# A change to a kernel

A Trainium2 kernel in raw Bass. Each change is traced through the code before it is run; then its result is given, and at the end why.

## The inputs

From the reference program:

~~~python
kernel_name = 'mk_adaln_d1_jaxref_r8_b6ec93'
~~~

The reference program's inputs, by name, type and shape:

~~~text
L0_attn_x: float32 [1, 2048, 128]
L0_attn_Wq: float32 [128, 1024]
L0_attn_bq: float32 [1024]
L0_attn_Wk: float32 [128, 256]
L0_attn_bk: float32 [256]
L0_attn_Wv: float32 [128, 256]
L0_attn_bv: float32 [256]
L0_attn_Wo: float32 [1024, 128]
L0_attn_bo: float32 [128]
L0_ffn_gate: float32 [128, 8]
L0_ffn_experts_w1: float32 [8, 128, 512]
L0_ffn_experts_w2: float32 [8, 512, 128]
L0_ffn_experts_w3: float32 [8, 128, 512]
L0_c: float32 [1, 128]
L0_wmod: float32 [128, 768]
~~~

## The kernel

This version passes the check below. Parts that the changes do not touch are left out, as marked.

~~~python
from contextlib import ExitStack
import numpy as np
import concourse.bass as bass
from concourse import mybir
ALU = mybir.AluOpType
ACT = mybir.ActivationFunctionType
AX = mybir.AxisListType
F32 = mybir.dt.float32
F32R = mybir.dt.float32r
BF16 = mybir.dt.bfloat16
P = 128
BANK = 512
HEAD = 64
HALF = HEAD // 2
LN_EPS = 1e-5
GATE_FLOOR = 0.25
MASKED = -1e30
ROPE_BASE = 10000.0
def rotary_tables(tokens):
    inv_freq = (1.0 / np.float32(ROPE_BASE) ** (np.arange(0, HEAD, 2, dtype=np.float32) / np.float32(HEAD)))
    angle = np.arange(tokens, dtype=np.float32)[:, None] * inv_freq.astype(np.float32)[None, :]
    cos, sin = np.cos(angle).astype(np.float32), np.sin(angle).astype(np.float32)
    return cos, np.concatenate([-sin, sin], 1)
def constants(tokens):
    cos, sin = rotary_tables(tokens)
    row, col = np.arange(P)[:, None], np.arange(P)[None, :]
    return {
        "k_cos": cos,
        "k_sin": sin,
        "k_ident": np.eye(P, dtype=np.float32),
        "k_causal": np.stack([np.where(col <= row, 0.0, MASKED), np.where(row <= col, 0.0, MASKED)], 1)
        .astype(np.float32),
    }
def block_kernel(nc, x_in, Wq, bq, Wk, bk, Wv, bv, Wo, bo, gate, w1, w2, w3, c, wmod,
                 cos, sin, ident_in, causal_in, out):
    T, E = x_in.shape[1], x_in.shape[2]
    GROUPS = Wk.shape[1] // HEAD
    QH = Wq.shape[1] // HEAD // GROUPS
    PAIRS = QH // 2
    TILES = T // P
    QK = (QH + 1) * HEAD
    QKV = QK + HEAD
    NX, INNER = w1.shape[0], w1.shape[2]
    IT = INNER // P
    SLOT_TILES = 2 * TILES + NX - 1
    SLOT_QUADS, Y_ROWS = 3, 8
    ROW = E + 4
    W_FIRST, W_STEP, FIRST, TOKEN = range(E, ROW)
    Y_SPACE = 3 * T + SLOT_TILES * P
    TB = BANK // P
    SCORE_BANKS, RING_BANKS, KEY_SLOTS = 2, 4, 5
    CHUNKS = TILES // TB
    SCALE = float(HEAD) ** -0.5
    assert E == P and SCALE == 0.125 and QH == 4
    PAIR_STEPS = range(CHUNKS * PAIRS)
    N_J = CHUNKS * PAIRS
    def weight(x):
        if x[0] in ("s", "max"):
            _, J, m, t, b = x if x[0] == "max" else (x[0], x[1], x[4], x[3], x[2])
            part = 1.0 if b < J % N_J // PAIRS else ((t + 1) if x[0] == "max" else (TB - t)) / TB
            return part * (3.78 if x[0] == "max" else 2.0)
        if x[0] == "gap":
            return x[1]
        return {"pv": 2.1, "qmax": 1.5, "proj": 3.0, "low": 3.0, "qk": 3.5, "poolsum": 0.01, "maxed": 0.25,
                "diagsum": 3.3, "quadsum": 0.01, "sum": 2.8, "rowsum": 12.6, "norm": 2.8, "modulation": 0.0,
                "out": 8.0}[x[0]]
    def maxima(J, m):
        return [("max", J, m, t, b) for t in range(TB) for b in range(J % N_J // PAIRS + 1)] + [("maxed", J, m)]
    def max_steps(J):
        first, second = maxima(J, 0), maxima(J, 1)
        return first + second[:3] + [("qmax", J, 0)] + second[3:]
    def parts(ch):
        i = ch * TB
        return [("proj", i), ("proj", i + 1), ("low", i), ("proj", i + 2), ("low", i + 1), ("proj", i + 3),
                ("low", i + 2), ("low", i + 3)]
    def turned(ch):
        return [("qk", ch * TB + t) for t in range(TB)]
    def tail_steps(J):
        steps = [("sum", J, m, piece) for m in range(2) for piece in range(3)]
        steps += [("rowsum", J), ("norm", J)]
        return steps + ([("out", J // PAIRS)] if J % PAIRS == PAIRS - 1 else [])
    def diag_steps(J):
        if J // PAIRS == CHUNKS - 1:
            return [("diagsum", J, m, part) for m in range(2) for part in range(2)]
        return [("poolsum", J, m, J // PAIRS) for m in range(2)]
    main = []
    starts, pending = [], []
    for J in PAIR_STEPS:
        starts.append(len(main))
        for q in range(J // PAIRS + 1):
            for r in range(TB):
                main += [("s", J, q, r, 0), ("s", J, q, r, 1)]
                if q < J // PAIRS and r % 2 == 0:
                    main.append(("gap", 2.1 * len(pending)))
                else:
                    main += pending
                    pending = []
                if r == (1 if q < J // PAIRS else 0) and q > 1:
                    if q < CHUNKS - 1:
                        main += [("poolsum", J, m, q - 1) for m in range(2)]
                    else:
                        main += [("quadsum", J, m, part) for m in range(2) for part in range(4)]
                pending.append(("pv", J, q, r))
    starts.append(len(main))
    before = np.cumsum([0.0] + [weight(x) for x in main])
    begin = [float(before[k]) for k in starts]
    begin += [begin[-1] + x for x in begin[1:3]]
    paired = [k for k in range(1, len(main)) if main[k][0] == main[k - 1][0] == "pv"]
    for k in paired:
        before[k] = before[k - 1]
    def place(items, lo, hi):
        at = [begin[int(x)] + (x % 1) * (begin[int(x) + 1] - begin[int(x)]) for x in (lo, hi)]
        ends = np.cumsum([weight(x) for x in items])
        return [(at[0] + (at[1] - at[0]) * float(end - weight(x) / 2) / float(ends[-1]), x)
                for x, end in zip(items, ends)]
    def merge(*placed):
        return [x for _, x in sorted((y for items in placed for y in items), key=lambda y: y[0])]
    end = N_J
    side = [
        place(maxima(2, 0), 0.5, 1.25),
        place([("qmax", 2, 0)] + maxima(2, 1), 1.27, 1.8),
        place(parts(2), 0.6, 2.59), place(turned(2), 2.59, 3.05), place(parts(3), 3.23, 4.08),
        place(turned(3), 3.84, 4.87),
        place(max_steps(3), 2.01, 2.95), place(max_steps(4), 2.82, 3.88), place(max_steps(5), 4.02, 4.88),
        place(max_steps(6), 4.89, 5.72), place(max_steps(7), 5.77, 6.8),
        place(diag_steps(5), 6.05, 6.1), place(tail_steps(5), 6.22, 6.84),
        place(diag_steps(6) + tail_steps(6), 7.0, 7.48),
    ] + [place([("qmax", J, 1)], J - 0.03, J - 0.02) for J in range(2, N_J)]\
      + [place(diag_steps(J), J + 1.02, J + 1.1) for J in range(5)]\
      + [place(tail_steps(J), J + 1.36, J + 2.02) for J in range(5)]
    next_group = [
        place(parts(CHUNKS), 5.1, 6.0), place(turned(CHUNKS), 6.1, 6.3), place(parts(CHUNKS + 1), 7.0, 7.8),
        place(maxima(end, 0) + maxima(end, 1), 6.85, 7.4), place(maxima(end + 1, 0) + maxima(end + 1, 1), 7.4, 7.9),
        place([("qmax", end, m) for m in range(2)], 7.9, 7.97),
        place([("qmax", end + 1, m) for m in range(2)], 8.02, 8.3),
        place(turned(CHUNKS + 1), 8.05, 8.5),
        place(diag_steps(7), 8.03, 8.4), place(tail_steps(7), 8.45, 9.3),
    ]
    last_pair = [place(diag_steps(7), 8.01, 8.38), place(tail_steps(7), 8.4, 9.0)]
    def group_order(*more):
        return [y for items in ([(float(b), x) for b, x in zip(before, main) if x[0] != "gap"], [(begin[end], x) for x in pending],
                                *side, *more) for y in items]
    def of_group(order, g):
        per_group = {"proj": TILES, "low": TILES, "qk": TILES, "out": CHUNKS}
        return [x if x[0] == "modulation" else (x[0], x[1] + g * per_group.get(x[0], N_J)) + x[2:] for x in order]
    lead_in = []
    maxima_first = max_steps(end) + [("qmax", end, 1)] + max_steps(end + 1) + [("qmax", end + 1, 1)]
    for k in range(2 * TB + 2):
        i = TILES + k
        lead_in += [("proj", i)] * (k < 2 * TB) + [("low", i - 1)] * (0 < k <= 2 * TB) + [("qk", i - 2)] * (k > 1)
        if k % 2 and k // 2 in range(1, 4):
            lead_in.append(("modulation", k // 2 - 1))
        if k > TB + 1:
            n = len(maxima_first) // TB if k < 2 * TB + 1 else len(maxima_first)
            lead_in += maxima_first[:n]
            maxima_first = maxima_first[n:]
    steps = of_group(lead_in, -1)
    placed = []
    for g in range(GROUPS):
        order = group_order(*(next_group if g < GROUPS - 1 else last_pair))
        at = [(p + g * begin[end], x) for (p, _), x in zip(order, of_group([x for _, x in order], g))]
        placed.append(at)
    steps += merge(*placed)
    class Counts:
        def __init__(self, order):
            self.order = order
            self.at = {}
            number = {}
            for x in order:
                self.at[x] = number.setdefault(x[0], 0)
                number[x[0]] += 1
            self.number = number
            self.slot_at, self.engine_of = {}, []
            for x in order:
                for key, engine in {
                    "proj": [(x, "dve")], "qk": [(("q",) + x[1:], "act"), (("k",) + x[1:], "act")],
                    "max": [(x, "dve")], "qmax": [(x, "act")], "rowsum": [(x, "dve")],
                    "out": [(x, "dve")],
                }.get(x[0], []):
                    self.slot_at[key] = len(self.engine_of)
                    self.engine_of.append(engine)
            self.vector_links = sum((x[0] == "maxed" and x[1] % N_J >= PAIRS)
                                    + (x[0] == "sum" and x[1] % N_J not in range(PAIRS) and x[3] == 1)
                                    + 2 * (x[0] == "rowsum")
                                    for x in order)
        def emptied(self, key):
            n = self.slot_at[key]
            return self.engine_of[n], self.engine_of[:n + 1].count(self.engine_of[n])
    def local(J):
        return J % N_J // PAIRS
    QUADS = 7
    quad_of, quad_owner = {}, []
    for x in steps:
        if x[0] == "s" and x[3] == 0:
            _, J, q, _, m = x
            if q < local(J) or q == 0:
                quad_of[J, m, q] = len(quad_owner)
                quad_owner.append((J, m, q))
    def acc_quad(J, m):
        return quad_of[J, m, max(local(J) - 1, 0)] % QUADS
    with ExitStack() as ctx:
        def sb(name, shape, dt=F32):
            return ctx.enter_context(nc.sbuf_tensor(name, shape, dt))
        def sem(name):
            return ctx.enter_context(nc.semaphore(name))
        PS = ctx.enter_context(nc.psum_tensor("PS", [P, 8, BANK], F32))
        SCORES, RING, AV = 0, 2, 6
        ident = sb("ident", [P, P])
        ident16 = sb("ident16", [P, P], BF16)
        causal16 = sb("causal16", [P, 2, P], BF16)
        cos_sb = sb("cos_sb", [P, TILES, HALF])
        sin_sb = sb("sin_sb", [P, TILES, HEAD])
        wqkv = sb("wqkv", [P, GROUPS, QKV])
        bqkv = sb("bqkv", [P, GROUPS, QKV])
        wo_sb = sb("wo_sb", [P, GROUPS, PAIRS, E])
        c_sb = sb("c_sb", [P, 1])
        ones = sb("ones", [P, HEAD])
        gate_sb = sb("gate_sb", [P, NX])
        modcol = sb("modcol", [P, 4])
        gates = sb("gates", [P, 2, E])
        XA = sb("XA", [P, TILES, E])
        hT = sb("hT", [P, TILES, P])
        stats = sb("stats", [P, TILES, 6])
        moments = sb("moments", [P, TILES, 2])
        rstd = sb("rstd", [P, TILES])
        qkv_sb = sb("qkv_sb", [P, 2, QK])
        rot_cos = sb("rot_cos", [P, QK])
        rot_sin = sb("rot_sin", [P, QK])
        rotated = sb("rotated", [P, 2, QK])
        QT_W, QMT_W, KT_W = 2 * QH * BANK, QH * BANK, 2 * KEY_SLOTS * BANK
        QMAX_W, QS_W, KS_W = 2 * TB * QH * P, TB * QH * 2 * HEAD, TB * 2 * P
        rounded = sb("rounded", [P, QT_W + QMT_W + KT_W + QMAX_W + QS_W + KS_W], F32R)
        area = {}
        at = 0
        for name, words in (("QT", QT_W), ("QMT", QMT_W), ("KT", KT_W), ("q_max", QMAX_W), ("q_split", QS_W),
                            ("k_split", KS_W)):
            area[name] = rounded[:, at:at + words]
            at += words
        QT = area["QT"].rearrange("p (c h n) -> p c h n", c=2, h=QH)
        QMT = area["QMT"].rearrange("p (h n) -> p h n", h=QH)
        KT = area["KT"].rearrange("p (a n) -> p a n", a=2)
        q_max = area["q_max"].rearrange("p (c t h n) -> p c t h n", c=2, t=TB, h=QH)
        q_split = area["q_split"].rearrange("p (t h a n) -> p t h a n", t=TB, h=QH, a=2)
        k_split = area["k_split"].rearrange("p (t a n) -> p t a n", t=TB, a=2)
        def key_at(tile):
            return tile // TB % KEY_SLOTS * BANK + tile % TB * P
        V = sb("V", [P, TILES + 2 * TB, HEAD])
        def values(i):
            g, t = divmod(i, TILES)
            return t + TILES if t < 2 * TB and g % 2 else t
        part_max = sb("part_max", [P, TB, CHUNKS])
        sum_cols = sb("sum_cols", [P, BANK])
        inv_cols = sb("inv_cols", [P, BANK // 32])
        inv_rows = sb("inv_rows", [P, BANK])
        attnT = sb("attnT", [P, PAIRS, BANK])
        full = sb("full", [P, QUADS, TB, BANK])
        diag = sb("diag", [P, 2, TB, BANK])
        X = full[:, 0].rearrange("p a b -> p (a b)").rearrange("p (i e) -> p i e", e=E)
        rows = full[:].rearrange("p q a b -> p (q a b)")[:, 0:TILES * ROW].rearrange("p (i e) -> p i e", e=ROW)
        normed = [full[:, 3].rearrange("p a b -> p (a b)").rearrange("p (i e) -> p i e", e=E), rows[:, :, 0:E]]
        wmod_sb = full[:, 1].rearrange("p a b -> p (a b)")[:, 0:6 * E]
        causal = full[:, 2, 0, 0:2 * P].rearrange("p (a b) -> p a b", b=P)
        silu_c, bo_sb, gate_bo = (full[:, 2, 1, n * P:(n + 1) * P] for n in range(3))
        gate_abs, gate_sign = (full[:, 2, 2, n * 2 * E:(n + 1) * 2 * E].rearrange("p (a b) -> p a b", b=E)
                               for n in range(2))
        flat = full[:].rearrange("p q a b -> p (q a b)")
        BLANK_QUAD = 4
        blank = flat[:, BLANK_QUAD * TB * BANK:BLANK_QUAD * TB * BANK + SLOT_TILES * ROW].rearrange("p (k e) -> p k e", e=ROW)
        flat_at = [TILES * ROW]
        def part_of_flat(words):
            at = flat_at[0]
            flat_at[0] += words
            assert flat_at[0] <= QUADS * TB * BANK
            return flat[:, at:at + words]
        raw_flat = part_of_flat(NX * 2 * INNER)
        raw = raw_flat.rearrange("p (x a n) -> p x a n", x=NX, a=2)
        returned = raw_flat[:, 0:2 * TILES * E].rearrange("p (c t e) -> p c t e", c=2, e=E)
        slots = part_of_flat(SLOT_QUADS * TB * ROW).rearrange("p (k e) -> p k e", e=ROW)
        hT_flat = part_of_flat(2 * BANK)
        hT_full = hT_flat.rearrange("p (b n) -> p b n", b=2)
        beats = hT_flat.rearrange("p (t a b) -> p t a b", a=NX, b=NX)
        silu_g = part_of_flat(2 * INNER).rearrange("p (b n) -> p b n", b=2)
        w2_sb = diag[:].rearrange("p m r n -> p (m r n)").rearrange("p (x t e) -> p x t e", x=NX, t=IT)
        parts_of = rounded[:, 0:NX * 4 * INNER].rearrange("p (x w a n) -> p x w a n", x=NX, w=2, a=2)
        h_parts = rounded[:, NX * 4 * INNER:NX * 4 * INNER + 4 * BANK].rearrange("p (b a n) -> p b a n", b=2, a=2)
        h_flat = hT[:].rearrange("p t n -> p (t n)")
        hidden = h_flat[:, 0:2 * INNER].rearrange("p (b n) -> p b n", b=2)
        hidden_T = h_flat[:, 2 * INNER:4 * INNER].rearrange("p (b t n) -> p b t n", b=2, t=IT)
        y_rows = attnT[:].rearrange("p j n -> p (j n)").rearrange("p (k e) -> p k e", e=E)
        spare = wqkv[:].rearrange("p g n -> p (g n)")
        spare_at = [0]
        def small(*shape):
            words = int(np.prod(shape))
            view = spare[:, spare_at[0]:spare_at[0] + words]
            spare_at[0] += words
            assert spare_at[0] <= GROUPS * QKV
            names = "abc"[:len(shape)]
            if len(shape) == 1:
                return view
            return view.rearrange("p (%s) -> p %s" % (" ".join(names), " ".join(names)),
                                  **{k: v for k, v in zip(names[1:], shape[1:])})
# ... lines 302 to 317 left out
        sent = nc.dram_tensor("sent", [SLOT_TILES * P, ROW], F32)
        made = nc.dram_tensor("made", [Y_SPACE, E], F32)
# ... lines 320 to 353 left out
        POOL_OPS = 4
# ... lines 355 to 357 left out
        ROUTER = 4 if out_bank != 4 else 5
        COUNTS = 6
        NORM_BANKS = ((0, 1, 2, 3), (SCORES, SCORES + 1, AV, AV + 1))
        NORM_PASSES = [(0, range(CHUNKS)), (1, range(CHUNKS - 1)), (1, range(CHUNKS - 1, CHUNKS))]
        def tiles_of(chunks):
            return slice(chunks[0] * TB, (chunks[-1] + 1) * TB)
        QUADS_OF_SLOTS = -(-SLOT_TILES // TB)
        def quad_tiles(n):
            return range(n * TB, min((n + 1) * TB, SLOT_TILES))
# ... lines 367 to 386 left out
            def fetch(k):
                tiles = quad_tiles(k)
                at = k % SLOT_QUADS * TB
                sp.dma_start(slots[:, at:at + len(tiles), :],
                             sent.ap()[tiles[0] * P:(tiles[-1] + 1) * P].rearrange("(k p) e -> p k e", p=P))\
                  .then_inc(fetched[k % SLOT_QUADS], 16)
# ... lines 393 to 413 left out
        def _(pool):
            chain = [0]
            def link(ins):
                chain[0] += 1
                ins.then_inc(pool_chain, 1)
                return chain[0]
# ... lines 420 to 432 left out
            def walk():
                for x in n.order:
                    if x[0] == "proj":
                        rotary(x)
                    elif x[0] == "poolsum":
# ... lines 438 to 450 left out
                        if ch:
                            pool.wait_ge(pv_done, n.at["pv", J, ch - 1, TB - 1] + 1)
                            for r in range(TB):
                                last = nc.gpsimd.tensor_tensor(acc[:, r, r * P:BANK], acc[:, r, r * P:BANK],
                                                               diag[:, m, r, r * P:BANK], ALU.add)
                        else:
                            for r in range(0, TB, 2):
                                last = nc.gpsimd.tensor_tensor(acc[:, r // 2, r * P:BANK], diag[:, m, r, r * P:BANK],
# ... lines 459 to 495 left out
            def split_rows(q):
                width = len(quad_tiles(q)) * P
                pool.wait_ge(x_rounded, q + 1)
                nc.gpsimd.tensor_tensor(h_parts[:, q % 2, 1, 0:width], hT_full[:, q % 2, 0:width],
                                        h_parts[:, q % 2, 0, 0:width].bitcast(F32), ALU.subtract).then_inc(x_split, 1)
            def send_back(k):
                pool.wait_ge(y_copied, k + 1)
                pool.wait_ge(back_ready, k // TB + 1)
                nc.gpsimd.indirect_dma_start(made.ap(), bass.IndirectOffsetOnAxis(ap=back_to[:, k:k + 1], axis=0),
                                             y_rows[:, k % Y_ROWS, :], None).then_inc(written[k % Y_ROWS], 16)
            split_rows(0)
            for k in range(SLOT_TILES):
                if k >= 2:
                    send_back(k - 2)
                if k % TB == 1 and k // TB + 1 < QUADS_OF_SLOTS:
                    split_rows(k // TB + 1)
            send_back(SLOT_TILES - 2)
            send_back(SLOT_TILES - 1)
        @block.scalar
        def _(act):
# ... lines 516 to 523 left out
            def norm(part):
                k, chunks = NORM_PASSES[part]
                act.wait_ge(var_ready, part + 1)
                nc.scalar.activation(rstd[:, tiles_of(chunks)], moments[:, tiles_of(chunks), 1], ACT.Sqrt)\
                  .then_inc(std_ready, 1)
                if k == 0:
                    act.wait_ge(modcol_ready, 1)
                for r in chunks:
                    act.wait_ge(norm_transposed, k * CHUNKS + r + 1)
                    nc.scalar.activation(hT[:, r * TB:(r + 1) * TB, :].rearrange("p a b -> p (a b)"), PS[:, NORM_BANKS[k][r], :],
                                         ACT.Identity, bias=modcol[:, 2 * k:2 * k + 1],
                                         scale=modcol[:, 2 * k + 1:2 * k + 2]).then_inc(hT_ready, 1)
            norm(0)
            def ring_to(dst, key, width, shape=None):
                slot = n.slot_at[key]
                act.wait_ge(ring_filled, slot + 1)
                src = PS[:, RING + slot % RING_BANKS, 0:width]
                if shape:
                    src = src.rearrange("p (a b) -> p a b", a=shape)
                nc.scalar.activation(dst, src, ACT.Copy).then_inc(ring_act, 1)
            def exps(x):
# ... lines 545 to 547 left out
                if q < ch:
                    k = quad_of[J, m, q]
                    if r == 0 and k >= QUADS:
                        oJ, om, oq = quad_owner[k - QUADS]
                        if oq >= local(oJ) - 1:
                            act.wait_ge(ring_filled, n.slot_at["rowsum", oJ] + 1)
                        else:
                            if ("poolsum", oJ, om, oq + 1) in n.at:
                                act.wait_ge(pool_added, n.at["poolsum", oJ, om, oq + 1] + 1)
                            else:
                                act.wait_ge(quad_added, n.at["quadsum", oJ, om, TB - 1] // TB + 1)
                    if r == 0 and k == BLANK_QUAD:
                        act.wait_ge(cleared, 16)
                    act.wait_ge(scores_ready, n.at[x] + 1)
                    nc.scalar.activation(full[:, k % QUADS, r, :], PS[:, bank, :], ACT.Exp).then_inc(probs_ready, 1)
                else:
                    if r == 0 and J > 0:
                        act.wait_ge(pv_done, n.at["pv", J - 1, local(J - 1), TB - 1] + 1)
                        if ("poolsum", J - 1, m, local(J - 1)) in n.at:
                            act.wait_ge(pool_added, n.at["poolsum", J - 1, m, local(J - 1)] + 1)
                        else:
                            act.wait_ge(diag_added, n.at["diagsum", J - 1, m, 1] // 2 + 1)
                    act.wait_ge(scores_ready, n.at[x] + 1)
                    nc.scalar.activation(diag[:, m, r, r * P:BANK], PS[:, bank, r * P:BANK], ACT.Exp)\
                      .then_inc(probs_ready, 1)
            def round_parts(x):
                b, ch = x[1] % TB, x[1] // TB
                act.wait_ge(rotated_ready, n.at[x] + 1)
                if ("k", x[1] - TB) in n.slot_at:
                    act.wait_ge(ring_filled, n.slot_at["k", x[1] - TB] + 1)
                q = rotated[:, b % 2, 0:QH * HEAD].rearrange("p (h n) -> p h n", n=HEAD)
                k = rotated[:, b % 2, QH * HEAD:QK].unsqueeze(1).broadcast_to([P, 2, HEAD])
                nc.scalar.copy(q_split[:, b, :, 0, :], q)
                nc.scalar.copy(k_split[:, b, 0, :].rearrange("p (a n) -> p a n", a=2), k).then_inc(parts_ready, 1)
                nc.scalar.copy(q_max[:, ch % 2, b, :, 0:HEAD], q).then_inc(q_max_ready, 1)
# ... lines 583 to 604 left out
            def turned_rows(q):
                width = len(quad_tiles(q)) * P
                act.wait_ge(x_turned, q + 1)
                if q >= 2:
                    act.wait_ge(x_split, q - 1)
                    act.wait_ge(gu_filled, (q - 1) * TB)
                nc.scalar.activation(hT_full[:, q % 2, 0:width], PS[:, 7, 0:width], ACT.Identity,
                                     bias=modcol[:, 2:3], scale=modcol[:, 3:4]).then_inc(x_scaled, 1)
                nc.scalar.activation(h_parts[:, q % 2, 0, 0:width], PS[:, 7, 0:width], ACT.Identity,
                                     bias=modcol[:, 2:3], scale=modcol[:, 3:4]).then_inc(x_rounded, 1)
            def y_out(k):
                act.wait_ge(y_filled, k + 1)
                if k >= Y_ROWS:
                    act.wait_ge(written[k % Y_ROWS], k // Y_ROWS * 16)
                act.wait_ge(back_ready, k // TB + 1)
                nc.scalar.activation(y_rows[:, k % Y_ROWS, :], PS[:, 5 + k % 2, 0:E], ACT.Copy,
                                     scale=weight_of[:, k:k + 1]).then_inc(y_copied, 1)
            turned_rows(0)
            for k in range(SLOT_TILES):
# ... lines 624 to 627 left out
                if k >= 2:
                    y_out(k - 2)
                if k % TB == 1 and k // TB + 1 < QUADS_OF_SLOTS:
                    turned_rows(k // TB + 1)
            for k in range(SLOT_TILES - 2, SLOT_TILES):
                y_out(k)
        @block.vector
        def _(dve):
            chain = [0]
            def link(ins):
                chain[0] += 1
                ins.then_inc(dve_chain, 1)
                dve.wait_ge(dve_chain, chain[0])
            def tile_stats(source, tiles):
                for i in tiles:
                    last = nc.vector.bn_stats(stats[:, i, :], source[:, i, :])
                link(last)
                for i in tiles:
                    last = nc.vector.bn_aggr(moments[:, i, :], stats[:, i, :])
                link(last)
            def norm_scale(part):
                t = tiles_of(NORM_PASSES[part][1])
                nc.vector.tensor_scalar(moments[:, t, 1], moments[:, t, 1], LN_EPS, None, ALU.add)\
                  .then_inc(var_ready, 1)
                dve.wait_ge(std_ready, part + 1)
                link(nc.vector.reciprocal(rstd[:, t], rstd[:, t]))
            def normalise(source, to, part):
                for r in NORM_PASSES[part][1]:
                    for i in range(r * TB, (r + 1) * TB):
                        last = nc.vector.tensor_scalar(to[:, i, :], source[:, i, :], moments[:, i, 0:1],
                                                       rstd[:, i:i + 1], ALU.subtract, ALU.mult)
                    last.then_inc(norm_ready, 1)
            def modulation(part):
# ... lines 661 to 672 left out
                elif part == 1:
                    nc.vector.tensor_tensor(XA[:], X[:], gate_bo[:].unsqueeze(1).broadcast_to([P, TILES, E]), ALU.add)
                else:
                    for g in range(GROUPS):
                        last = nc.vector.tensor_tensor(wo_sb[:, g], wo_sb[:, g],
# ... lines 678 to 696 left out
            def vlink(ins):
                vlinks[0] += 1
                ins.then_inc(vector_chain, 1)
                dve.wait_ge(vector_chain, vlinks[0])
            def step(x):
                def ring_wait(key):
                    dve.wait_ge(ring_filled, n.slot_at[key] + 1)
                    return RING + n.slot_at[key] % RING_BANKS
# ... lines 705 to 725 left out
                elif kind == "max":
                    _, J, m, t, b = x
                    ch = J % N_J // PAIRS
                    bank = ring_wait(x)
                    width = BANK if b < ch else (t + 1) * P
                    if ch == 0:
                        nc.vector.tensor_reduce(q_max[:, 0, t, 2 * (J % PAIRS) + m, HEAD:HEAD + 1],
                                                PS[:, bank, 0:width], AX.X, ALU.max, negate=True).then_inc(ring_dve, 1)
                    else:
                        nc.vector.reduce_max(part_max[:, t, b:b + 1], PS[:, bank, 0:width], AX.X).then_inc(ring_dve, 1)
                elif kind == "maxed":
# ... lines 737 to 765 left out
                elif kind == "sum":
# ... lines 767 to 769 left out
                    if piece == 0:
                        if ("poolsum", J, m, ch) in n.at:
                            dve.wait_ge(pool_added, n.at["poolsum", J, m, ch] + 1)
                        else:
                            dve.wait_ge(diag_added, n.at["diagsum", J, m, 1] // 2 + 1)
                    if ch == 0:
# ... lines 776 to 778 left out
                    elif piece < 2:
                        ins = nc.vector.tensor_tensor(acc[:, piece], acc[:, piece], acc[:, piece + 2], ALU.add)
                        if piece == 1:
                            vlink(ins)
                    else:
                        nc.vector.tensor_tensor(acc[:, 0], acc[:, 0], acc[:, 1], ALU.add).then_inc(sum_ready, 1)
                elif kind == "rowsum":
                    J = x[1]
# ... lines 787 to 792 left out
                elif kind == "norm":
                    J = x[1]
# ... lines 795 to 887 left out
            def addresses(q):
                dve.wait_ge(fetched[q % SLOT_QUADS], (q // SLOT_QUADS + 1) * 16)
                tiles = slice(quad_tiles(q)[0], quad_tiles(q)[-1] + 1)
                at = q % SLOT_QUADS * TB
                tail = [slots[:, at:at + len(quad_tiles(q)), k] for k in (W_FIRST, W_STEP, FIRST, TOKEN)]
                link(nc.vector.tensor_tensor(other[:, tiles], tail[2], owner_of[:, tiles], ALU.not_equal))
                link(nc.vector.tensor_tensor(weight_of[:, tiles], other[:, tiles], tail[1], ALU.mult))
                nc.vector.tensor_tensor(weight_of[:, tiles], weight_of[:, tiles], tail[0], ALU.add)
                nc.vector.scalar_tensor_tensor(out=back_to[:, tiles], in0=other[:, tiles], scalar=float(T), in1=tail[3],
                                               op0=ALU.mult, op1=ALU.add).then_inc(back_ready, 1)
            def hidden_out(k):
                dve.wait_ge(hidden_turned, k + 1)
                if k >= 2:
                    dve.wait_ge(y_filled, k - 1)
                nc.vector.tensor_copy(hidden_T[:, k % 2].rearrange("p t n -> p (t n)"), PS[:, 4, :])\
                  .then_inc(hidden_copied, 1)
            addresses(0)
            for k in range(SLOT_TILES):
# ... lines 906 to 910 left out
                if k >= 1:
                    hidden_out(k - 1)
                if k % TB == 1 and k // TB + 1 < QUADS_OF_SLOTS:
                    addresses(k // TB + 1)
            hidden_out(SLOT_TILES - 1)
            def of_chunk(t, ch):
                return t[:, ch * TB:(ch + 1) * TB].rearrange("p a b -> p (a b)")
# ... lines 918 to 923 left out
        def _(pe):
# ... lines 925 to 934 left out
            def norm(part):
                k, chunks = NORM_PASSES[part]
                if k == 0:
                    pe.wait_ge(ld_const, 80)
                for r in chunks:
                    pe.wait_ge(norm_ready, k * CHUNKS + r + 1)
                    for t in range(TB):
                        last = nc.tensor.transpose(PS[:, NORM_BANKS[k][r], t * P:(t + 1) * P], normed[k][:, r * TB + t, :], ident[:])
                    last.then_inc(norm_transposed, 1)
# ... lines 944 to 947 left out
            def need(s, value):
                if known.get(id(s), 0) < value:
                    known[id(s)] = value
                    pe.wait_ge(s, value)
            def step(x):
                def ring_bank(key):
                    k = n.slot_at[key]
                    if k >= RING_BANKS:
                        engine = n.engine_of[k - RING_BANKS]
                        need(ring_sem[engine], n.engine_of[:k - RING_BANKS + 1].count(engine))
                    return RING + k % RING_BANKS
                def taken(key):
                    if key in n.slot_at:
                        engine, count = n.emptied(key)
                        need(ring_sem[engine], count)
# ... lines 963 to 980 left out
                elif kind == "max":
# ... lines 982 to 985 left out
                    last_bank = b == ch
                    w = (t + 1) * P if last_bank else BANK
                    keys = key_at(J // N_J * TILES + b * TB)
                    last = nc.tensor.matmul(PS[:, bank, 0:w], QT[:, ch % 2, h, t * P:(t + 1) * P],
# ... lines 990 to 1005 left out
                elif kind == "s":
# ... lines 1007 to 1012 left out
                    keys = key_at(J // N_J * TILES + q * TB + r)
                    q0 = r * P if q == ch else 0
                    bank = SCORES + k % SCORE_BANKS
                    o = PS[:, bank, q0:BANK]
# ... lines 1017 to 1024 left out
                elif kind == "pv":
                    _, J, q, r = x
                    ch = local(J)
                    need(probs_ready, n.at["s", J, q, r, 1] + 1)
                    if q == 0 and r == 0 and J >= 2:
                        need(attn_ready, n.at["norm", J - 2] + 1)
                    kt = q * TB + r
                    q0 = r * P if q == ch else 0
                    for m in range(2):
                        pT = full[:, quad_of[J, m, q] % QUADS, r, :] if q < ch else diag[:, m, r, q0:BANK]
                        last = nc.tensor.matmul(PS[HEAD * m:HEAD * (m + 1), AV + J % 2, q0:BANK],
                                                V[:, values(J // N_J * TILES + kt), :],
                                                pT, start=(kt == 0), stop=(kt == ch * TB + TB - 1))
                    last.then_inc(pv_done, 1)
                elif kind == "rowsum":
                    J = x[1]
# ... lines 1041 to 1078 left out
            def turn_rows(q):
                pe.wait_ge(fetched[q % SLOT_QUADS], (q // SLOT_QUADS + 1) * 16)
                if q >= 1:
                    pe.wait_ge(x_rounded, q)
                for j, k in enumerate(quad_tiles(q)):
                    last = nc.tensor.transpose(PS[:, 7, j * P:(j + 1) * P], slots[:, q % SLOT_QUADS * TB + j, 0:E], ident[:])
                last.then_inc(x_turned, 1)
            def gate_up(k):
# ... lines 1087 to 1093 left out
                for a, w, part in ((0, 0, 0), (0, 0, 1), (0, 1, 0), (0, 1, 1), (1, 0, 0), (1, 1, 0)):
                    last = nc.tensor.matmul(PS[:, bank + w, :], h_parts[:, q % 2, a, j * P:(j + 1) * P],
                                            parts_of[:, bass.ds(e, 1), w, part, :].rearrange("p o n -> p (o n)"),
                                            start=(a == 0 and part == 0), stop=(a == 1))
                last.then_inc(gu_filled, 1)
                return e
            def turn_hidden(k):
                pe.wait_ge(hidden_ready, k + 1)
                if k >= 1:
                    pe.wait_ge(hidden_copied, k)
                for t in range(IT):
                    last = nc.tensor.transpose(PS[:, 4, t * P:(t + 1) * P], hidden[:, k % 2, t * P:(t + 1) * P], ident[:])
                last.then_inc(hidden_turned, 1)
            def down(k, e):
                pe.wait_ge(hidden_copied, k + 1)
                if k >= 2:
                    pe.wait_ge(y_copied, k - 1)
                for t in range(IT):
                    last = nc.tensor.matmul(PS[:, 5 + k % 2, 0:E], hidden_T[:, k % 2, t, :],
                                            w2_sb[:, bass.ds(e, 1), t, :].rearrange("p o n -> p (o n)"),
                                            start=(t == 0), stop=(t == IT - 1))
                last.then_inc(y_filled, 1)
# ... lines 1116 to 1120 left out
            for k in range(SLOT_TILES):
# ... lines 1122 to 1124 left out
                if k >= 1:
                    turn_hidden(k - 1)
                if k % TB == 1 and k // TB + 1 < QUADS_OF_SLOTS:
                    turn_rows(k // TB + 1)
            down(SLOT_TILES - 2, experts[SLOT_TILES - 2])
            turn_hidden(SLOT_TILES - 1)
            down(SLOT_TILES - 1, experts[SLOT_TILES - 1])
_INS = ["L0_attn_x", "L0_attn_Wq", "L0_attn_bq", "L0_attn_Wk", "L0_attn_bk", "L0_attn_Wv", "L0_attn_bv",
        "L0_attn_Wo", "L0_attn_bo", "L0_ffn_gate", "L0_ffn_experts_w1", "L0_ffn_experts_w2",
        "L0_ffn_experts_w3", "L0_c", "L0_wmod"]
_OUTS = [((1, 2048, 128), "float32")]
def kernel(**inputs):
# ... lines 1137 to 1144 left out
    for name, a in laid.items():
        arrays[f"in_{name}_dram"] = a
        args.append(nc.dram_tensor(f"in_{name}_dram", a.shape, _mybir.dt.from_np(a.dtype), kind="ExternalInput").ap())
    for i, (shape, dtype) in enumerate(_OUTS):
        dt = _mybir.dt.from_np(_np.dtype(dtype))
        args.append(nc.dram_tensor(f"out_{i}_dram", shape, dt, kind="ExternalOutput").ap())
# ... lines 1151 to 1154 left out
~~~

## The check

Each version is built for the chip and then run in the instruction-level simulator with its race detector on. The run must end, and the outputs must be finite and agree with the reference within bounds. A version can fail by a data race, a semaphore race, a deadlock, NaN or inf, wrong values, a read of memory that it has not written, or a refusal by the build. The simulator fills memory that was never written with NaN and refuses most reads of bytes that still belong to an earlier tile.

## Change 1, to the kernel above

~~~diff
--- before.py
+++ after.py
@@ -90,12 +90,12 @@
         for q in range(J // PAIRS + 1):
             for r in range(TB):
                 main += [("s", J, q, r, 0), ("s", J, q, r, 1)]
-                if q < J // PAIRS and r % 2 == 0:
+                if J >= PAIRS and r % 2 == 0:
                     main.append(("gap", 2.1 * len(pending)))
                 else:
                     main += pending
                     pending = []
-                if r == (1 if q < J // PAIRS else 0) and q > 1:
+                if r == 1 and q > 1:
                     if q < CHUNKS - 1:
                         main += [("poolsum", J, m, q - 1) for m in range(2)]
                     else:
~~~

### Trace

1. Hunk one: the deferral condition `q < J // PAIRS and r % 2 == 0` becomes `J >= PAIRS and r % 2 == 0`. For a pair with ch >= 1, the diagonal block q == ch now also defers `pending` at r = 0 and 2. Hunk two: the insertion point of `poolsum`/`quadsum` for q == ch moves from r == 0 to r == 1. Only list order, `before`, `begin` and the derived counts move; no buffer, bank, shape or semaphore is new.

2. Ranges: T = 2048, TILES = 16, TB = 4, CHUNKS = 4, PAIRS = 2, N_J = 8. J = 0, 1 are unchanged. For J = 2, q = 1: s(r0) pair, gap; s(r1) pair, then pv(2,0,3) and pv(2,1,0); s(r2) pair, gap; s(r3) pair, then pv(2,1,1) and pv(2,1,2). One pv is left pending, as before. J = 7, q = 3 gives the same pattern. No pv is lost, and kt still rises from 0, so `start=(kt == 0)` and `stop` keep their places.

3. Can PE stall by running r = 1 scores before the r = 0 pv? With `SCORE_BANKS` = 2, s(J,ch,1) needs the exps of s(J,ch,0). That exp waits for `pv_done` of J-1's last pv and for J-1's `poolsum` or `diagsum`. The last pv of J-1 is flushed at q = 0, r = 1 of J. Nothing in that chain awaits a deferred pv of J. The slots `diag[:, m, r]` are distinct per r, so the later reads meet no overwrite; the next overwrite waits for `pv_done` at TB-1.

4. Sums: for ch = 2, `poolsum(J,m,1)` follows the r = 1 flush, which contains pv(J,1,3). For ch = 3, `quadsum` also sits after pv(J,2,3). Both still follow the last reader of the quad in list order and precede `diag_steps(J)`, placed at J+1.02, 6.05 or 7.0 onward.

5. Times: a diagonal block grew from 10 + 8.4 to 10 + 12.6, so each J >= 2 lengthens by 4.2 (J = 2: 47 to 51.2; J = 4: 75.6 to 79.8; J = 7: about 104.3 to 108.5). `place` uses fractions of `begin`, so side items stretch along with it. Does any dependent pair swap?

6. `parts(3)` against `turned(3)`, measured from begin[3]. Before: low14 45.1, qk12 48.6, low15 50.4, with J = 4 starting at 47.0. After: low14 49.0, qk12 52.7, low15 54.7, with J = 4 starting at 51.2. The order is the same, and qk12, which replaces the odd QT chunk, still follows the s steps of J = 3.

7. Quad reuse, `QUADS` = 7. Tightest is k = 27, (7,1,2), whose owner k = 20 is (6,0,2), so its exp waits for rowsum(6). That lies near 7.38; the q = 2 block of J = 7 begins near 7.53 (was 7.55). k = 17 waits for rowsum(4) near 5.83, before J = 6. k = 25 waits for `quadsum(6,0,3)`, now at r = 1 of J = 6's last block, well before J = 7. These close in order.

8. Group border: s(8,0,0,m) exps wait for diagsum(7), placed at 8.03 to 8.4. The interval after begin[8] is copied from begin[1:3], which J = 0, 1 alone determine (16.3 for the first), so diagsum(7,0,1) stays at +2.75 and diagsum(7,1,1) at +5.77, against s(8,0,1,·) at +4 and +5.5. Items below 8 stay below it. No new cycle arises. `last_pair` behaves likewise.

9. Does `attn_ready` for norm(J-2) still precede pv(J,0,0)? tail(J-2) ends at J+0.02 at latest for J = 2 to 6; pv(J,0,0) is flushed past J's first 10 weight units, against 0.02 × 108 = 2.2 at most. It holds. tail(5) and tail(6) end earlier in their intervals.

10. Max streams: `max_steps(3)` ends at 2.95 and `max_steps(4)` starts at 2.82, sharing `part_max` on one in-order list. J = 2 and J = 3 scale equally, so this interleaving is the same list order. qmax(4,0), near 3.3, still comes after the s steps of J = 2 that use its QMT head.

11. Counts: `n.at`, `slot_at`, `engine_of`, `quad_of` and `vector_links` are rebuilt from the new order, so wait values follow. Parts of `exps`, `step` and `walk` are left out and are not guessed at.

12. The riskiest new access is the delayed pv read of `diag` and of `full` quad ch-1. It is closed by the `pv_done` wait before diag is rewritten, and, for ch = 1 and 2, by the pool's `pv_done` wait before the accumulation. No fault was met; the forecast is a pass, with residual risk in the reordered unseen lines.

Verdict before the run: it passes the check (chance of passing: 85 in 100).

### Result

The version passed the check. It also gave the right result on a Trainium2 chip.

## Why change 1 passed

A near version deadlocked:

~~~text
DeadlockException: Deadlock detected!
simulate(): machine quiescent with 13 timeline(s) still parked — deadlock:
  Core 0: PE waits for ACT, ACT waits for PE.
  Core 0: PE is stuck at I-7731 (Matmult, kernel.py:1017): probs_ready (Sem126) is 8 and must be >= 9. ACT I-1738 (Activation, kernel.py:571) would add 1, but comes 1 instruction after I-1737, where ACT is stuck; 631 more instructions would add to it.
  Core 0: ACT is stuck at I-1737 (EventSemaphore, just before kernel.py:571): pv_done (Sem127) is 3 and must be >= 4. PE I-7751 (Matmult, kernel.py:1035) would add 1, but comes 15 instructions after I-7731, where PE is stuck; 316 more instructions would add to it.
[cut]
~~~

From that version to this one:

~~~diff
--- before.py
+++ after.py
@@ -91,5 +91,5 @@
             for r in range(TB):
                 main += [("s", J, q, r, 0), ("s", J, q, r, 1)]
-                if r % 2 == 0:
+                if J >= PAIRS and r % 2 == 0:
                     main.append(("gap", 2.1 * len(pending)))
                 else:
~~~

The easiest place to break is a diagonal block that is also the first block of its pair. There, `act.wait_ge(pv_done, n.at["pv", J - 1, local(J - 1), TB - 1] + 1)` holds the first exp until the previous pair's last pv. With `SCORE_BANKS` = 2, PE cannot pass `("s", J, 0, 1, 0)` until that exp is done.

The near version defers at even r in every pair. Pair 0 then leaves pv(0,0,3) pending, and pair 1 keeps it behind the scores of r = 1. The message fits exactly: pair 0 gives 8 exps and 3 finished pv. PE wants `probs_ready` 9, ACT wants `pv_done` 4, and the Matmult that would give it comes 15 instructions after the one where PE is stuck.

`J >= PAIRS` excludes pairs 0 and 1, so pair 1 flushes pv(0,0,3) right after its r = 0 scores. In pairs 2 to 7 the first block has q = 0 < ch. Its exps write `full`, not `diag`, and skip that wait. The carried pv is flushed at r = 1 there, before the diagonal block. At a group border, `[(begin[end], x) for x in pending]` puts the carried pv ahead of the next group's scores, since the sort is stable and the earlier group comes first.

The rule comes from the code and the message: no pv may sit in PE order behind a score whose bank waits for it.

The trace in hindsight. Step 3 decided it: for the changed pairs the carried pv leaves at q = 0, r = 1, before any exp awaits it. The near run confirms that chain for pair 1.

Step 7 is false in "Tightest is k = 27". k = 21, (6,1,2), is owned by k = 14, (5,0,1), and waits for rowsum(5), near 6.58, while its score s(6,2,0,1) stands near 6.55. It holds because the score that needs its bank, s(6,2,1,1), comes near 6.60.

Step 10 is false in "near 3.3": qmax(4,0) falls near 3.46, which still follows pair 2.

The score-bank wait in step 3 lies in left-out lines; the near message shows it. The pass settles step 12's doubt about reordered lines for the simulator, and the chip run gave the right result.

To carry over. When a change delays matmuls behind later scores in one PE order, check the first block of each pair: if its exp waits for a delayed matmul and that matmul sits in PE order behind the score that needs the bank of that exp, the two engines lock.
